# A change to a kernel

A Trainium2 kernel in Tile. Each change is traced through the code before it is run; then its result is given, and at the end why.

## The inputs

The reference program's inputs, by name, type and shape:

~~~text
x: float32 [3125, 256]
src: int32 [53125]
dst: int32 [53125]
edge_type_16: int32 [53125]
edge_weight: float32 [53125]
L0_gnn_thetas: float32 [3, 256, 256]
L0_gnn_phis: float32 [3, 256, 256]
L0_gnn_gammas: float32 [3, 256]
L0_gnn_betas: float32 [3, 256]
L1_gnn_basis1: float32 [8, 256, 256]
L1_gnn_att1: float32 [16, 8]
L1_gnn_root1: float32 [256, 256]
L1_gnn_bias1: float32 [256]
L1_gnn_ln1_g: float32 [256]
L1_gnn_ln1_b: float32 [256]
L1_gnn_basis2: float32 [8, 256, 256]
L1_gnn_att2: float32 [16, 8]
L1_gnn_root2: float32 [256, 256]
L1_gnn_bias2: float32 [256]
L1_gnn_ln2_g: float32 [256]
L1_gnn_ln2_b: float32 [256]
L2_gnn_W: float32 [256, 256]
L2_gnn_b: float32 [256]
L3_gnn_Wqkv: float32 [256, 768]
L3_gnn_bqkv: float32 [768]
L3_gnn_ln_attn_g: float32 [256]
L3_gnn_ln_attn_b: float32 [256]
L3_gnn_ln_res_g: float32 [256]
L3_gnn_ln_res_b: float32 [256]
L3_gnn_W_in: float32 [256, 1024]
L3_gnn_b_in: float32 [1024]
L3_gnn_W_out: float32 [1024, 256]
L3_gnn_b_out: float32 [256]
~~~

## The kernel

This version passes the check below. Parts that the changes do not touch are left out, as marked.

~~~python
from contextlib import ExitStack
import numpy as np
import concourse.bass as bass
import concourse.tile as tile
from concourse import mybir
from concourse._compat import with_exitstack
F32 = mybir.dt.float32
BF = mybir.dt.bfloat16
I32 = mybir.dt.int32
AF = mybir.ActivationFunctionType
OP = mybir.AluOpType
AX = mybir.AxisListType
PSUM = bass.MemoryType.PSUM
DRAM = bass.MemoryType.DRAM
N = 3125
E = 53125
D = 256
T = 25
KS = [42, 24, 22, 21, 20, 20, 19, 18, 18, 17, 17, 17, 16, 16, 15, 15, 14, 14, 14, 13, 13, 12, 11, 10, 9]
NRS = [128] * 24 + [53]
SO = [sum(KS[:j]) for j in range(T)]
S = sum(KS)
EP, EC = 125, 425
PADF = 48
EPS = 1e-5
KP = [k + 1 for k in KS]
def windows(kp, nr):
    nch = -(-nr * kp // 128)
    win = []
    for c in range(nch):
        n0 = 128 * c // kp
        n1 = min((128 * c + 127) // kp, nr - 1)
        win.append((n0, n1))
    return win
WIN = [windows(KP[j], NRS[j]) for j in range(T)]
NCH = [len(w) for w in WIN]
WID = [max(b - a + 1 for a, b in w) for w in WIN]
CO = [sum(NCH[:j]) for j in range(T)]
SC = sum(NCH)
# ... lines 40 to 44 left out
MTOT = _o
def emask_np():
    m = np.zeros((128, MTOT), np.float32)
    for j in range(T):
        kp, o, w = KP[j], MOFF[(KP[j], NRS[j])], WID[j]
        for c, (n0, n1) in enumerate(WIN[j]):
            for e in range(128):
                n = (128 * c + e) // kp
                if n <= n1:
                    m[e, o + c * w + n - n0] = 1.0
    return m
def extra():
    return {"emask": emask_np()}
ORD3 = [22, 0] + list(range(1, 22)) + [23, 24]
def bc(t, free, off=0, parts=None):
    a = t if isinstance(t, bass.AP) else t[:]
    p = list(a.ap[0])
    if parts is not None:
        p = [p[0], parts]
    return bass.AP(tensor=a.tensor, offset=a.offset + off, ap=[p] + [list(f) for f in free])
class Kern:
    def __init__(self, tc, ins, out, stop=None):
        self.tc, self.nc, self.i, self.out, self.stop = tc, tc.nc, ins, out, stop
        self.done = False
    def gather(self, out, table, idx, axis=0):
        self.nc.gpsimd.indirect_dma_start(
            out=out, out_offset=None, in_=table,
            in_offset=bass.IndirectOffsetOnAxis(ap=idx, axis=axis))
    def run(self):
        with ExitStack() as ctx:
            self.top(ctx)
    def top(self, ctx):
        tc, nc = self.tc, self.nc
        self.cst = ctx.enter_context(tc.tile_pool(name="cst", bufs=1))
        self.dr = ctx.enter_context(tc.tile_pool(name="dr", bufs=1, space=DRAM))
        self.constants()
        self.pos = self.cst.tile([128, S], I32, name="pos_nm")
        self.mask = self.cst.tile([128, S], F32, name="mask_nm")
        self.nperm = self.cst.tile([128, T], I32, name="nperm")
        self.nf = self.cst.tile([128, T], F32, name="nf")
        self.key = self.cst.tile([128, T], F32, name="keyp")
        self.flg = self.cst.tile([128, 2 * T + 5], F32, name="flg")
        nc.vector.memset(self.flg, 0.0)
        self.idxb = self.cst.tile([128, T], I32, name="idxb")
        self.etab = self.dr.tile([(2 * PADF + E) * 3], F32, name="etab")
        self.tabs = [self.dr.tile([T * 128, 257 if l == 0 else 256], F32, name=f"ptab{l}") for l in range(3)]
        self.x1t = self.dr.tile([T * 128, 256], F32, name="x1t")
        self.h1t = self.dr.tile([T * 128, 256], F32, name="h1t")
        self.yt = self.dr.tile([T * 128, 256], F32, name="yt")
        self.qvt = self.dr.tile([T * 128, 512], F32, name="qvt")
        self.kt = self.dr.tile([T * 128, 256], F32, name="kt")
        self.fl = [self.dr.tile([3, 128 * KP[j]], F32, name=f"fl{j}") for j in range(T)]
        self.xpc = ExitStack()
        xpp = self.xpc.enter_context(tc.tile_pool(name="xpp", bufs=1, side="right"))
        self.xp = [xpp.tile([128, D], F32, name=f"xp{j}") for j in range(T)]
        with ExitStack() as c0:
            self.xT = c0.enter_context(tc.tile_pool(name="xTp", bufs=1, side="right")).tile([128, 2, T * 128], F32, name="xT")
            with ExitStack() as c1:
# ... lines 103 to 105 left out
                ep = c0.enter_context(tc.tile_pool(name="em", bufs=1, side="right"))
                self.coef = ep.tile([128, SC, 16], F32, name="coef")
                self.emi = ep.tile([128, SC], I32, name="emi")
# ... lines 109 to 123 left out
        bad = self.cst.tile([1, 1], I32, name="bad")
        with tc.tile_pool(name="fin", bufs=1) as fp, tc.tile_pool(name="finp", bufs=1, space=PSUM) as fpp:
            fs = fp.tile([128, 1], F32, name="fs")
            nc.vector.tensor_reduce(fs, self.flg, AX.X, OP.add)
            ps = fpp.tile([1, 1], F32, name="fps")
# ... lines 129 to 134 left out
    def dump(self, tiles, key):
        if self.stop != key:
            return False
        for j in range(T):
            nr = NRS[j]
            self.scatter(tiles[j][:nr], j)
        self.done = True
        return True
    def scatter(self, src, j):
        nr = NRS[j]
        self.nc.gpsimd.indirect_dma_start(
            out=self.out, out_offset=bass.IndirectOffsetOnAxis(ap=self.nperm[:nr, j:j + 1], axis=0),
            in_=src, in_offset=None)
    def constants(self):
        nc, cst = self.nc, self.cst
        it = cst.tile([128, 128], I32, name="it_pf")
        nc.gpsimd.iota(it, pattern=[[1, 128]], base=0, channel_multiplier=-1)
        self.ident = cst.tile([128, 128], F32, name="ident")
        nc.vector.tensor_scalar(self.ident, it, 0.0, None, OP.is_equal)
        self.uincl = cst.tile([128, 128], F32, name="uincl")
        nc.vector.tensor_scalar(self.uincl, it, 0.0, None, OP.is_ge)
        self.ustr = cst.tile([128, 128], F32, name="ustr")
        nc.vector.tensor_scalar(self.ustr, it, 0.0, None, OP.is_gt)
        self.ltstr = cst.tile([64, 64], F32, name="ltstr")
        nc.vector.tensor_scalar(self.ltstr, it[:64, :64], 0.0, None, OP.is_lt)
        self.sh64 = cst.tile([64, 128], F32, name="sh64")
        nc.vector.tensor_scalar(self.sh64, it[:64, :], 64.0, None, OP.is_equal)
        self.ones = cst.tile([128, 128], F32, name="ones")
        nc.vector.memset(self.ones, 1.0)
        self.ioc = cst.tile([128, 128], F32, name="ioc")
        nc.gpsimd.iota(self.ioc, pattern=[[1, 128]], base=0, channel_multiplier=0,
                       allow_small_or_imprecise_dtypes=True)
        self.iocb = cst.tile([128, 128], BF, name="iocb")
        nc.vector.tensor_copy(self.iocb, self.ioc)
        self.iop = cst.tile([128, 1], F32, name="iop")
        nc.gpsimd.iota(self.iop, pattern=[[0, 1]], base=0, channel_multiplier=1,
                       allow_small_or_imprecise_dtypes=True)
        self.kcb = cst.tile([128, T], F32, name="kcb")
        for j in range(T):
            nc.vector.memset(self.kcb[:, j:j + 1], float((PADF - KS[j] - 1) * 3))
        self.real = cst.tile([128, T], F32, name="real")
        nc.vector.memset(self.real, 1.0)
        nc.vector.tensor_scalar(self.real[:, T - 1:T], self.iop, 53.0, None, OP.is_lt)
    def wL0(self, ctx):
        nc, tc = self.nc, self.tc
        wp = ctx.enter_context(tc.tile_pool(name="w0", bufs=1))
        self.w0 = [wp.tile([128, 2, 512], F32, name=f"w0_{l}") for l in range(3)]
        self.gam = wp.tile([128, 3, 2], F32, name="gam")
        self.bet = wp.tile([128, 3, 2], F32, name="bet")
# ... lines 184 to 186 left out
        with tc.tile_pool(name="w0l", bufs=2) as lp, tc.tile_pool(name="w0p", bufs=2, space=PSUM) as pp:
            for l in range(3):
                th = lp.tile([128, 2, 256], F32, name="th")
                ph = lp.tile([128, 2, 256], F32, name="ph")
# ... lines 191 to 193 left out
                for s, w in enumerate((th, ph)):
                    ps = pp.tile([128, 2, 256], F32, name="wps")
# ... lines 196 to 199 left out
    def pre(self, ctx):
        nc, tc = self.nc, self.tc
        p = ctx.enter_context(tc.tile_pool(name="pre", bufs=1))
        pp = ctx.enter_context(tc.tile_pool(name="prep", bufs=2, space=PSUM))
        p2 = ctx.enter_context(tc.tile_pool(name="prep2", bufs=2, space=PSUM))
        dsti = p.tile([EP, EC + 1], I32, name="dsti")
        nc.vector.memset(dsti[:, EC:EC + 1], -1)
        nc.sync.dma_start(dsti[:, :EC], self.i["dst"].rearrange("(p c) -> p c", p=EP))
        raw = p.tile([EP, 3, EC], I32, name="raw")
# ... lines 209 to 212 left out
        for c in range(T):
            nc.scalar.dma_start(self.xp[c][:NRS[c]], xi[c * 128:c * 128 + NRS[c]])
        lo_i = p.tile([EP, EC + 1], I32, name="lo_i")
        lob = p.tile([EP, EC + 1], BF, name="lob")
        hib = p.tile([EP, EC + 1], BF, name="hib")
# ... lines 218 to 222 left out
        hp = hctx.enter_context(tc.tile_pool(name="hist", bufs=1))
        ohl = hp.tile([EP, 64, EC + 1], BF, name="ohl")
        ohh = hp.tile([EP, 49, EC + 1], BF, name="ohh")
# ... lines 226 to 229 left out
        tabi = p.tile([EP, EC, 3], F32, name="tabi")
# ... lines 231 to 233 left out
        zt = p.tile([1, PADF * 3], F32, name="zt")
# ... lines 235 to 239 left out
        for c in range(T):
            nr = NRS[c]
            tp = p2.tile([128, 2, 128], F32, name="tp")
            for k in range(2):
                nc.tensor.transpose(tp[:, k, :nr], self.xp[c][:nr, k * 128:(k + 1) * 128], self.ident[:nr, :nr])
            nc.scalar.copy(xTo[:, :, c * 128:c * 128 + nr], tp[:, :, :nr])
        cps = pp.tile([64, 49], F32, name="cps", tag="sm")
        for c in range(EC):
            nc.tensor.matmul(cps, ohl[:, :, c], ohh[:, :, c], start=(c == 0), stop=(c == EC - 1))
        c64 = p.tile([64, 49], F32, name="c64")
        nc.vector.tensor_copy(c64, cps)
        hctx.close()
        pl = ctx.enter_context(tc.tile_pool(name="prel", bufs=1))
        pt = pl.tile([128, T, 257], F32, name="pt")
        for c in range(T):
            nr = NRS[c]
            pq = p2.tile([128, 256], F32, name="pq")
            for k in range(2):
                nc.tensor.matmul(pq[:nr], xTo[:, k, c * 128:c * 128 + nr], self.w0[0][:, k, :256], start=(k == 0), stop=(k == 1))
            nc.scalar.copy(pt[:nr, c, :256], pq[:nr])
        cp = pp.tile([128, T], F32, name="cp", tag="sm")
        nc.tensor.matmul(cp, self.ident[:64, :], bc(c64, [[2, 25]]), start=True, stop=False)
        nc.tensor.matmul(cp[:, :24], self.sh64, bc(c64, [[2, 24]], off=1), start=False, stop=True)
        cnt = p.tile([128, T], F32, name="cnt")
        nc.vector.tensor_copy(cnt, cp)
        cum = p.tile([128, T], F32, name="cum")
# ... lines 266 to 268 left out
        ep = pp.tile([128, T], F32, name="ep", tag="sm")
        nc.tensor.matmul(ep, self.uincl, cnt, start=True, stop=False)
        nc.tensor.matmul(ep, self.ones, cum, start=False, stop=True)
        epi = p.tile([128, T], I32, name="epi")
        nc.vector.tensor_copy(epi, ep)
        pay = p.tile([128, T, 5], BF, name="pay")
        e0 = p.tile([128, T], I32, name="e0")
# ... lines 276 to 281 left out
        kb = p.tile([128, T], F32, name="kb")
# ... lines 283 to 285 left out
        oh = pl.tile([128, T, 64], BF, name="ohk")
        nc.vector.tensor_tensor(oh, bc(pay, [[5, T], [0, 64]], off=2), bc(self.iocb, [[0, T], [1, 64]]), OP.is_equal)
        ce = p.tile([128, T + 1, 64], BF, name="ce")
# ... lines 289 to 291 left out
        rr = p.tile([128, 64], F32, name="rr")
        nc.vector.tensor_copy(rr, ce[:, T])
        tk = pp.tile([64, 1], F32, name="tk", tag="sm")
        nc.tensor.matmul(tk, rr, self.ones[:, 0:1], start=True, stop=True)
        tb = p.tile([64, 128], F32, name="tb")
        nc.vector.tensor_copy(tb, bc(tk, [[0, 128]]))
        bp = pp.tile([128, 64], F32, name="bp", tag="sm")
        nc.tensor.matmul(bp, self.ustr, rr, start=True, stop=False)
        nc.tensor.matmul(bp, tb, self.ltstr, start=False, stop=True)
        b_s = p.tile([128, 64], F32, name="b_s")
        nc.vector.tensor_copy(b_s, bp)
        w = p.tile([128, T, 64], F32, name="w")
        nc.vector.tensor_tensor(w, ce[:, :T], bc(b_s, [[0, T], [1, 64]]), OP.add)
        nc.vector.tensor_tensor(w, w, oh, OP.mult)
        posf = p.tile([128, T], F32, name="posf")
        nc.vector.tensor_reduce(posf, w, AX.X, OP.add)
        nc.vector.tensor_copy(pt[:, :, 256], posf)
        posi = p.tile([128, T], I32, name="posi")
        nc.vector.tensor_copy(posi, posf)
        pli = p.tile([128, T], I32, name="pli")
        plo = p.tile([128, T], F32, name="plo")
        phb = p.tile([128, T], BF, name="phb")
        nc.vector.tensor_scalar(pli, posi, 127, None, OP.bitwise_and)
        nc.vector.tensor_copy(plo, pli)
        phi_ = p.tile([128, T], I32, name="phi")
        nc.vector.tensor_scalar(phi_, posi, 7, None, OP.arith_shift_right)
        nc.vector.tensor_copy(phb, phi_)
        ohj = p.tile([128, T, T], BF, name="ohj")
        nc.vector.tensor_tensor(ohj, bc(phb, [[1, T], [0, T]]), bc(self.iocb, [[0, T], [1, T]]), OP.is_equal)
        mvp = p.tile([128, T, 5, T], BF, name="mvp")
        nc.vector.tensor_tensor(mvp, bc(ohj, [[T, T], [0, 5], [1, T]]), bc(pay, [[5, T], [1, 5], [0, T]]), OP.mult)
        ohr = p.tile([128, T, 128], BF, name="ohr")
        ip = pp.tile([128, 5, T], F32, name="ip", tag="sm")
# ... lines 325 to 327 left out
        ip_s = p.tile([128, 5, T], F32, name="ip_s")
        nc.vector.tensor_copy(ip_s, ip)
        ef = p.tile([128, T], F32, name="ef")
# ... lines 331 to 339 left out
    def spawn(self, gen):
        self.pend.append(gen)
    def tick(self, n=1):
        for _ in range(n):
            for g in list(self.pend):
                try:
                    next(g)
                except StopIteration:
                    self.pend.remove(g)
    def drain(self):
        while self.pend:
            self.tick()
    def L0(self, ctx):
        nc, tc = self.nc, self.tc
        bp = ctx.enter_context(tc.tile_pool(name="l0b", bufs=3))
        gp = ctx.enter_context(tc.tile_pool(name="l0g", bufs=9))
        wk = ctx.enter_context(tc.tile_pool(name="l0w", bufs=2))
        st = ctx.enter_context(tc.tile_pool(name="l0s", bufs=1))
        pq_ = ctx.enter_context(tc.tile_pool(name="l0pq", bufs=2, space=PSUM))
        tp_ = ctx.enter_context(tc.tile_pool(name="l0tp", bufs=2, space=PSUM))
        pp_ = ctx.enter_context(tc.tile_pool(name="l0pp", bufs=3, space=PSUM))
        ep = ctx.enter_context(tc.tile_pool(name="emp", bufs=2))
        eps_ = ctx.enter_context(tc.tile_pool(name="emps", bufs=1, space=PSUM))
        self.pend = []
        blks, sels, fls = {}, {}, {}
        att = st.tile([16, 16], F32, name="att")
        nc.scalar.dma_start(att[:, :8], self.i["L1_gnn_att1"])
        nc.scalar.dma_start(att[:, 8:], self.i["L1_gnn_att2"])
        is15 = st.tile([16, 1], F32, name="is15")
        nc.vector.tensor_scalar(is15, self.iop[:16], 15.0, None, OP.is_equal)
        def checks():
            f = self.flg
            kc = st.tile([128, T], F32, name="kc")
            nc.vector.scalar_tensor_tensor(kc, self.key, 3.0, self.kcb, OP.mult, OP.add)
            nc.vector.tensor_scalar(f[:, T:2 * T], kc, float(3 * PADF), None, OP.is_gt)
            with tc.tile_pool(name="chk", bufs=1) as cp:
                sd = cp.tile([EP, 3, EC], I32, name="c_sd")
# ... lines 377 to 381 left out
                t = cp.tile([EP, EC], F32, name="c_t")
                nc.vector.tensor_tensor(t, sd[:, 2], sd[:, 1], OP.is_lt)
                nc.vector.tensor_reduce(f[:EP, 2 * T:2 * T + 1], t, AX.X, OP.add)
                a = cp.tile([EP, 2, EC], I32, name="c_a")
                q = cp.tile([EP, 2, EC], I32, name="c_q")
                g = cp.tile([EP, 2, EC], I32, name="c_g")
                w = cp.tile([EP, 2, EC], F32, name="c_w")
                v = t
                r = cp.tile([EP, 4], F32, name="c_r")
                ri = cp.tile([EP, 2, 4], I32, name="c_ri")
                rf = cp.tile([EP, 8], F32, name="c_rf")
# ... lines 393 to 408 left out
                ps = tp_.tile([128, 2, 128], F32, name="tp")
# ... lines 410 to 413 left out
        def fetch(j):
            K, nr = KS[j], NRS[j]
            blk = bp.tile([128, KS[0] + 1, 3], F32, name="blk")
            tot = (2 * PADF + E) * 3
# ... lines 418 to 422 left out
            d = bp.tile([128, KS[0]], F32, name="dsel")
            sel = bp.tile([128, KS[0]], I32, name="sel")
# ... lines 425 to 427 left out
        def fetch2(j):
            K, nr, blk = KS[j], NRS[j], blks[j]
            nc.vector.tensor_tensor(self.flg[:nr, j:j + 1], blk[:nr, K:K + 1, 0], self.nf[:nr, j:j + 1], OP.not_equal)
            fl = bp.tile([128, 3, KP[0]], F32, name="fl")
            if nr < 128:
                nc.vector.memset(fl, 0.0)
            nc.vector.tensor_scalar(fl[:nr, 0, K:K + 1], self.iop[:nr], float(128 * j), None, OP.add)
            nc.vector.tensor_copy(fl[:nr, 1, :K + 1], blk[:nr, :K + 1, 1])
            nc.vector.tensor_tensor(fl[:nr, 2, :K], blk[:nr, :K, 2], self.mask[:nr, SO[j]:SO[j] + K], OP.mult)
            nc.vector.tensor_copy(fl[:nr, 2, K:K + 1], blk[:nr, K:K + 1, 2])
            fls[j] = fl
        def fetch_x(j):
            nr = NRS[j]
            self.gather(self.xp[j][:nr], self.i["x"], self.nperm[:nr, j:j + 1])
            yield
            yield
            tp = tp_.tile([128, 2, 128], F32, name="tp")
            for k in range(2):
                nc.tensor.transpose(tp[:, k, :nr], self.xp[j][:nr, k * 128:(k + 1) * 128], self.ident[:nr, :nr])
            yield
            nc.scalar.copy(self.xT[:, :, j * 128:j * 128 + nr], tp[:, :, :nr])
        def emprep(j):
            kp, nch, nr = KP[j], NCH[j], NRS[j]
            fl = self.fl[j]
            ema = ep.tile([KP[0], 128], F32, name="ema")
# ... lines 453 to 455 left out
            ps = eps_.tile([128, 512], F32, name="emps")
# ... lines 457 to 459 left out
            for c0 in range(0, nch, 8):
                g = min(8, nch - c0)
                et = ep.tile([16, 1024], F32, name="et16")
                ew = ep.tile([16, 1024], F32, name="ew16")
# ... lines 464 to 472 left out
                ps = eps_.tile([128, 512], F32, name="emps")
# ... lines 474 to 476 left out
        def epil(l, j, acc, stat):
            K, nr = KS[j], NRS[j]
            pq = pq_.tile([128, 512], F32, name="pq")
            for k in range(2):
# ... lines 481 to 487 left out
            tp = tp_.tile([128, 2, 128], F32, name="tp")
# ... lines 489 to 494 left out
        def x1gen(j):
            nr = NRS[j]
            tp = tp_.tile([128, 2, 128], F32, name="tp")
            for k in range(2):
                nc.tensor.transpose(tp[:nr, k, :], self.xT[:, k, j * 128:j * 128 + nr], self.ident)
            yield
            u = wk.tile([128, 256], F32, name="ptl", bufs=4)
            nc.vector.tensor_tensor(u[:nr], tp[:nr].rearrange("p a b -> p (a b)"), self.xp[j][:nr], OP.add)
            yield from self.ln(wk, u[:nr], self.xp[j][:nr], nr)
            nc.sync.dma_start(self.x1t[j * 128:j * 128 + nr], self.xp[j][:nr])
            yield
            yield from self.tr(tp_, self.xp[j], self.xT[:, :, j * 128:j * 128 + nr], nr)
        for l in range(3):
            stat = st.tile([128, 2, T, 6], F32, name=f"stat{l}")
            rl = 257 if l == 0 else 256
            if l == 0:
                fetch(0)
                fetch(1)
            for j in range(T):
                K, nr = KS[j], NRS[j]
                if l == 0:
                    if j + 2 < T:
# ... lines 517 to 521 left out
                acc = wk.tile([128, 4, 256], F32, name="acc", bufs=3)
                prev = None
                for ci, k0 in enumerate(range(0, K, 4)):
                    g = min(4, K - k0)
                    t = gp.tile([128, 4, 257], F32, name="g")
# ... lines 527 to 547 left out
            mv = st.tile([128, 2, 2], F32, name=f"mv{l}")
            for k in range(2):
                nc.vector.bn_aggr(mv[:, k], stat[:, k].rearrange("p a b -> p (a b)"))
            sc = st.tile([128, 2, 2], F32, name=f"sc{l}")
            ve = st.tile([128, 2], F32, name=f"ve{l}")
# ... lines 553 to 558 left out
            for c0 in range(0, N, 512):
# ... lines 560 to 562 left out
                for j in range(c0 // 128, (c1 + 127) // 128):
                    nr = NRS[j]
                    if l < 2:
                        pq = pp_.tile([128, 256], F32, name="pp")
                        for k in range(2):
                            nc.tensor.matmul(pq[:nr], self.xT[:, k, j * 128:j * 128 + nr], self.w0[l + 1][:, k, :256], start=(k == 0), stop=(k == 1))
                        ptl = wk.tile([128, 256], F32, name="ptl", bufs=4)
# ... lines 570 to 576 left out
    def ln(self, pool, u, out, nr):
        nc = self.nc
        st = pool.tile([128, 6], F32, name="ln_st", bufs=4)
        mv = pool.tile([128, 2], F32, name="ln_mv", bufs=4)
        rs = pool.tile([128, 1], F32, name="ln_rs", bufs=4)
        nc.vector.bn_stats(st[:nr], u)
        nc.vector.bn_aggr(mv[:nr], st[:nr])
        nc.vector.tensor_scalar(rs[:nr], mv[:nr, 1:2], EPS, None, OP.add)
        nc.scalar.activation(rs[:nr], rs[:nr], AF.Sqrt)
        yield
        nc.vector.reciprocal(rs[:nr], rs[:nr])
        nc.vector.tensor_scalar(out, u, mv[:nr, 0:1], rs[:nr], OP.subtract, OP.mult)
    def tr(self, psp, src, dst, nr, name="tp"):
        nc = self.nc
        tp = psp.tile([128, 2, 128], F32, name=name)
        for k in range(2):
            nc.tensor.transpose(tp[:, k, :nr], src[:nr, k * 128:(k + 1) * 128], self.ident[:nr, :nr])
        yield
        nc.scalar.copy(dst, tp[:, :, :nr])
    def lnf(self, *a):
        for _ in self.ln(*a):
            pass
    def bcl(self, pool, name, ap):
        t = pool.tile([128, ap.shape[0]], F32, name=name)
        self.nc.scalar.dma_start(t, ap.partition_broadcast(128))
        return t
    def L1(self, ctx):
        nc, tc = self.nc, self.tc
        wp = ctx.enter_context(tc.tile_pool(name="l1w", bufs=1))
        em = wp.tile([128, MTOT], F32, name="emask")
        nc.scalar.dma_start(em, self.i["emask"])
        basis, root, bias, lg, lb = [], [], [], [], []
        for li in (1, 2):
            b = wp.tile([128, 8, 2, 256], F32, name=f"basis{li}")
            nc.scalar.dma_start(b, self.i[f"L1_gnn_basis{li}"].rearrange("b (k p) o -> p b k o", p=128))
            basis.append(b)
            r = wp.tile([128, 2, 256], F32, name=f"root{li}")
# ... lines 614 to 617 left out
            bi = wp.tile([1, 256], F32, name=f"bias{li}")
# ... lines 619 to 622 left out
        w2 = wp.tile([128, 2, 256], F32, name="w2")
        nc.scalar.dma_start(w2, self.i["L2_gnn_W"].rearrange("(k p) o -> p k o", p=128))
        rc = wp.tile([128, T], F32, name="rc")
        nc.vector.tensor_scalar(rc, self.key, 1.0, None, OP.add)
        self.dinv = self.cst.tile([128, T], F32, name="dinv")
# ... lines 628 to 630 left out
        gp = ctx.enter_context(tc.tile_pool(name="l1g", bufs=24))
        wk = ctx.enter_context(tc.tile_pool(name="l1k", bufs=2))
        zp_ = ctx.enter_context(tc.tile_pool(name="l1z", bufs=2, space=PSUM))
        yp_ = ctx.enter_context(tc.tile_pool(name="l1y", bufs=1, space=PSUM))
        mvw = max(NCH[j] * WID[j] * 8 for j in range(T))
        def epil(li, j, zt, zs, halves):
            nr = NRS[j]
            q = len(halves) - 1
            self.evac(zs, zt, halves, q)
            y2 = yp_.tile([128, 256], F32, name="y2")
# ... lines 641 to 644 left out
            yp = yp_.tile([128, 256], F32, name="yp")
# ... lines 646 to 651 left out
            t = wk.tile([128, 256], F32, name="t")
            nc.scalar.activation(t[:nr], yp[:nr], AF.Copy, scale=rc[:nr, j:j + 1])
            u = wk.tile([128, 256], F32, name="u")
# ... lines 655 to 658 left out
            if li == 0:
                hh = wk.tile([128, 256], F32, name="hh")
# ... lines 661 to 664 left out
            else:
# ... lines 666 to 668 left out
                xt = wk.tile([128, 2, 128], F32, name="xt")
                yield from self.tr(yp_, self.xp[j], xt[:, :, :nr], nr)
                yw = yp_.tile([128, 256], F32, name="yw")
# ... lines 672 to 674 left out
                hh = wk.tile([128, 256], F32, name="hh")
                nc.scalar.activation(hh[:nr], yw[:nr], AF.Copy, scale=self.dinv[:nr, j:j + 1])
                nc.sync.dma_start(self.yt[j * 128:j * 128 + nr], hh[:nr])
        for li in range(2):
            table = (self.x1t, self.h1t)[li]
            for j in range(T):
                K, kp, nr, nch, wd = KS[j], KP[j], NRS[j], NCH[j], WID[j]
                mv = wk.tile([128, mvw], F32, name="mv")
                o = MOFF[(kp, nr)]
                nc.vector.tensor_tensor(
                    mv[:, :nch * wd * 8].rearrange("p (c w b) -> p c w b", c=nch, w=wd),
                    bc(em, [[wd, nch], [1, wd], [0, 8]], off=o),
                    bc(self.coef, [[16, nch], [0, wd], [1, 8]], off=CO[j] * 16 + li * 8), OP.mult)
                halves = [(0, min(nr, 64))] + ([(64, nr)] if nr > 64 else [])
                zt = [zp_.tile([128, 2, 512], F32, name="z") for _ in halves]
                first = [True, True]
                zs = wk.tile([128, 2, 8, 128], F32, name="zs")
                done = 0
                for c in range(nch):
                    g = gp.tile([128, 256], F32, name="gx")
                    self.gather(g, table[:N], self.emi[:, CO[j] + c:CO[j] + c + 1])
                    n0, n1 = WIN[j][c]
                    for q, (a, b) in enumerate(halves):
# ... lines 698 to 705 left out
                        first[q] = False
                    if done == 0 and len(halves) == 2 and n1 >= 64 and (c + 1 == nch or WIN[j][c + 1][0] >= 64):
                        self.evac(zs, zt, halves, 0)
                        done = 1
                    if c % 2 == 1 or kp < 16:
                        self.tick()
                self.spawn(epil(li, j, zt, zs, halves))
            self.drain()
        self.dump(self.xp, "x2")
    def evac(self, zs, zt, halves, q):
        a, b = halves[q]
        for h in range(2):
            self.nc.scalar.copy(zs[:, h, :, a:b], bc(zt[q], [[1, 8], [8, b - a]], off=h * 512))
    def L23(self, ctx):
        nc, tc = self.nc, self.tc
        wp = ctx.enter_context(tc.tile_pool(name="l3w", bufs=1))
        b2 = self.bcl(wp, "b2", self.i["L2_gnn_b"])
        wq = wp.tile([128, 2, 768], F32, name="wq")
        win = wp.tile([128, 2, 1024], F32, name="win")
        wout = wp.tile([128, 8, 256], F32, name="wout")
        bq = wp.tile([1, 768], F32, name="bq")
        bi = wp.tile([128, 8], F32, name="bi")
        bo = wp.tile([1, 256], F32, name="bo")
        gb = wp.tile([128, 4, 2], F32, name="gb")
# ... lines 730 to 741 left out
        with tc.tile_pool(name="l3wp", bufs=1, space=PSUM) as pp:
            ps = pp.tile([1, 768], F32, name="wps")
# ... lines 744 to 748 left out
            ps = pp.tile([128, 8], F32, name="bps")
# ... lines 750 to 753 left out
            for k in range(2):
                nc.vector.tensor_scalar(wq[:, k, :256], wq[:, k, :256], gb[:, 0, k:k + 1], 1.0 / 16.0, OP.mult, OP.mult)
                nc.vector.tensor_scalar(wq[:, k, 256:], wq[:, k, 256:], gb[:, 0, k:k + 1], None, OP.mult)
                nc.vector.tensor_scalar(win[:, k], win[:, k], gb[:, 2, k:k + 1], None, OP.mult)
        self.pend = []
        with ExitStack() as c1:
            gp = c1.enter_context(tc.tile_pool(name="l2g", bufs=10))
            wk = c1.enter_context(tc.tile_pool(name="l2k", bufs=3))
            pp = c1.enter_context(tc.tile_pool(name="l2p", bufs=2, space=PSUM))
            def epil2(j, acc):
                nr = NRS[j]
                u = wk.tile([128, 256], F32, name="u")
                nc.vector.scalar_tensor_tensor(u[:nr], acc[:nr], self.dinv[:nr, j:j + 1], b2[:nr], OP.mult, OP.add)
                nc.vector.scalar_tensor_tensor(u[:nr], u[:nr], 0.0, self.xp[j][:nr], OP.max, OP.add)
                yield from self.ln(wk, u[:nr], self.xp[j][:nr], nr)
                h = wk.tile([128, 256], F32, name="h")
                yield from self.ln(wk, self.xp[j][:nr], h[:nr], nr)
                yield
                ht = wk.tile([128, 2, 128], F32, name="ht")
                yield from self.tr(pp, h, ht[:, :, :nr], nr)
                qp = pp.tile([128, 768], F32, name="qp")
# ... lines 775 to 779 left out
                qs = wk.tile([128, 768], F32, name="qs")
# ... lines 781 to 784 left out
            for j in range(T):
                K, nr = KS[j], NRS[j]
                acc = wk.tile([128, 256], F32, name="acc", bufs=4)
                nc.sync.dma_start(acc[:nr], self.yt[j * 128:j * 128 + nr])
                nc.vector.tensor_scalar(acc[:nr], acc[:nr], 2.0, None, OP.mult)
                for k0 in range(0, K, 4):
                    g = gp.tile([128, 4, 256], F32, name="g2")
                    for k in range(min(4, K - k0)):
                        s = SO[j] + k0 + k
                        self.gather(g[:nr, k], self.yt[:N], self.pos[:nr, s:s + 1])
                        nc.vector.scalar_tensor_tensor(acc[:nr], g[:nr, k], self.mask[:nr, s:s + 1], acc[:nr], OP.mult, OP.add)
                    self.tick()
                self.spawn(epil2(j, acc))
            self.drain()
            if self.dump(self.xp, "x3"):
                return
        gp = ctx.enter_context(tc.tile_pool(name="l3g", bufs=12))
        wk = ctx.enter_context(tc.tile_pool(name="l3k", bufs=2))
        pp = ctx.enter_context(tc.tile_pool(name="l3p", bufs=1, space=PSUM))
        def lna(u, out, nr):
            st = wk.tile([128, 6], F32, name="la_st", bufs=4)
            mv = wk.tile([128, 2], F32, name="la_mv", bufs=4)
            rs = wk.tile([128, 2], F32, name="la_rs", bufs=4)
            nc.vector.bn_stats(st[:nr], u)
            nc.vector.bn_aggr(mv[:nr], st[:nr])
            nc.vector.tensor_scalar(rs[:nr, 0:1], mv[:nr, 1:2], EPS, None, OP.add)
            nc.scalar.activation(rs[:nr, 0:1], rs[:nr, 0:1], AF.Sqrt)
            yield
            nc.vector.reciprocal(rs[:nr, 0:1], rs[:nr, 0:1])
            nc.vector.scalar_tensor_tensor(rs[:nr, 1:2], mv[:nr, 0:1], -1.0, rs[:nr, 0:1], OP.mult, OP.mult)
            yield
            nc.scalar.activation(out, u, AF.Identity, bias=rs[:nr, 1:2], scale=rs[:nr, 0:1])
        def score(g, kk, k0, gn, sc, nr):
            pr = wk.tile([128, 4, 256], F32, name="pr", bufs=5)
            nc.vector.tensor_tensor(pr[:nr, :gn], g[:nr, :gn, :256], bc(kk, [[0, gn], [1, 256]], parts=nr), OP.mult)
            nc.vector.tensor_reduce(sc[:nr, k0:k0 + gn], pr[:nr, :gn].rearrange("p g (h d) -> p g h d", d=32), AX.X, OP.add)
        def epil3(j, sc, mb, groups):
            K, nr = KS[j], NRS[j]
            nc.vector.tensor_tensor(sc[:nr, 1:K + 1], sc[:nr, 1:K + 1], bc(mb, [[1, K], [0, 8]], parts=nr), OP.add)
            m = wk.tile([128, 3, 8], F32, name="m")
            nc.vector.tensor_reduce(m[:nr, 0], sc[:nr, :K + 1].rearrange("p k h -> p h k"), AX.X, OP.max)
            nc.vector.tensor_tensor(sc[:nr, :K + 1], sc[:nr, :K + 1], bc(m, [[0, K + 1], [1, 8]], parts=nr), OP.subtract)
            nc.scalar.activation(sc[:nr, :K + 1], sc[:nr, :K + 1], AF.Exp)
            yield
            nc.vector.tensor_reduce(m[:nr, 1], sc[:nr, :K + 1].rearrange("p k h -> p h k"), AX.X, OP.add)
            nc.vector.reciprocal(m[:nr, 2], m[:nr, 1])
            ap_ = pp.tile([128, 256], F32, name="ap", bufs=2)
            for gi, (g, k0, gn) in enumerate(groups):
                pr = wk.tile([128, 4, 256], F32, name="pr", bufs=5)
                nc.vector.tensor_tensor(pr[:nr, :gn].rearrange("p g (h d) -> p g h d", d=32),
                                        bc(g, [[512, gn], [32, 8], [1, 32]], off=256, parts=nr),
                                        bc(sc, [[8, gn], [1, 8], [0, 32]], off=k0 * 8, parts=nr), OP.mult)
                for k in range(gn):
                    nc.tensor.matmul(ap_[:nr], self.ident[:nr, :nr], pr[:nr, k], start=(k0 + k == 0), stop=(k0 + k == K))
                if gi % 2 == 1:
                    yield
            yield
            xx = wk.tile([128, 256], F32, name="xx", bufs=3)
            nc.vector.tensor_tensor(xx[:nr].rearrange("p (h d) -> p h d", d=32), ap_[:nr].rearrange("p (h d) -> p h d", d=32),
                                    bc(m, [[1, 8], [0, 32]], off=16, parts=nr), OP.mult)
            nc.vector.tensor_tensor(xx[:nr], xx[:nr], self.xp[j][:nr], OP.add)
            y = wk.tile([128, 256], F32, name="y", bufs=3)
            yield from lna(xx[:nr], y[:nr], nr)
            yield
            yt = wk.tile([128, 2, 128], F32, name="yt")
            yield from self.tr(pp, y, yt[:, :, :nr], nr)
            hp = pp.tile([128, 8, 128], F32, name="hp")
            gt = wk.tile([128, 8, 128], F32, name="gt")
            for f in range(8):
                for k in range(2):
                    nc.tensor.matmul(hp[:, f, :nr], win[:, k, f * 128:(f + 1) * 128], yt[:, k, :nr], start=(k == 0), stop=(k == 1))
                if f == 3:
                    yield
            yield
            for f in range(8):
                nc.scalar.activation(gt[:, f, :nr], hp[:, f, :nr], AF.Gelu, bias=bi[:, f:f + 1])
            yield
            op = pp.tile([128, 256], F32, name="op")
            nc.tensor.matmul(op[:nr], self.ones[0:1, :nr], bo, start=True, stop=False)
            nc.tensor.matmul(op[:nr], self.ident[:nr, :nr], self.xp[j][:nr], start=False, stop=False)
            for f in range(8):
                nc.tensor.matmul(op[:nr], gt[:, f, :nr], wout[:, f], start=False, stop=(f == 7))
            yield
            nc.vector.tensor_tensor(xx[:nr], op[:nr], xx[:nr], OP.add)
            fo = wk.tile([128, 256], F32, name="fo")
            yield from lna(xx[:nr], fo[:nr], nr)
            yield
            self.scatter(fo[:nr], j)
        for j in ORD3:
            K, nr = KS[j], NRS[j]
            kk = wk.tile([128, 256], F32, name="kk", bufs=3)
            nc.sync.dma_start(kk[:nr], self.kt[j * 128:j * 128 + nr])
            mb = wk.tile([128, KS[0]], F32, name="mb", bufs=3)
            nc.vector.tensor_scalar(mb[:nr, :K], self.mask[:nr, SO[j]:SO[j] + K], 1e30, -1e30, OP.mult, OP.add)
            sc = wk.tile([128, KP[0], 8], F32, name="sc", bufs=3)
            groups = []
            for k0 in range(0, K + 1, 4):
                gn = min(4, K + 1 - k0)
                g = gp.tile([128, 4, 512], F32, name="g3")
                for k in range(gn):
# ... lines 885 to 888 left out
                    self.gather(g[:nr, k], self.qvt[:N], self.pos[:nr, s:s + 1])
                groups.append((g, k0, gn))
                score(g, kk, k0, gn, sc, nr)
                self.tick(2 if K > 14 else 3)
            self.spawn(epil3(j, sc, mb, groups))
        self.drain()
    def slow(self, ctx):
        nc, tc = self.nc, self.tc
        P, C = EP, EC
        NT = 25
        big = ctx.enter_context(tc.tile_pool(name="sb", bufs=1))
        edst = big.tile([P, 4, C], I32, name="s_e")
# ... lines 901 to 904 left out
        efl = big.tile([P, 2, C], F32, name="s_f")
        nc.vector.tensor_copy(efl[:, 0], edst[:, 1])
        nc.sync.dma_start(efl[:, 1], self.i["edge_weight"].rearrange("(p c) -> p c", p=P))
        xs = big.tile([P, NT, 256], F32, name="s_x")
        nc.sync.dma_start(xs, self.i["x"].rearrange("(t p) d -> p t d", p=P))
        dr = ctx.enter_context(tc.tile_pool(name="sdr", bufs=1, space=DRAM))
        tab = dr.tile([N, 256], F32, name="s_tab")
        htab = dr.tile([N, 4096], F32, name="s_h")
        qvt = dr.tile([N, 768], F32, name="s_qkv")
        scd = dr.tile([E, 8], F32, name="s_sc")
        mtd = dr.tile([N, 8], F32, name="s_m")
        ps2 = ctx.enter_context(tc.tile_pool(name="sps", bufs=2, space=PSUM))
        sm = ctx.enter_context(tc.tile_pool(name="ssm", bufs=2))
        dinv = big.tile([P, NT], F32, name="s_dinv")
        cnt = big.tile([P, NT], F32, name="s_cnt")
        def trn(src, dst):
            tp = ps2.tile([128, 2, 128], F32, name="s_tp")
            for k in range(2):
                nc.tensor.transpose(tp[:, k, :P], src[:, k * 128:(k + 1) * 128], self.ident[:P, :P])
            nc.scalar.copy(dst, tp[:, :, :P])
        def segsum(acc, width, build):
            with tc.tile_pool(name="sgg", bufs=2) as g, tc.tile_pool(name="sg1", bufs=1) as g1:
                io = g1.tile([P, N], F32, name="s_io")
                nc.gpsimd.iota(io, pattern=[[1, N]], base=0, channel_multiplier=0, allow_small_or_imprecise_dtypes=True)
                nc.vector.memset(acc, 0.0)
                with tc.For_i(0, C, 1) as c:
                    ix = g.tile([P, 4], I32, name="s_ix")
                    nc.vector.tensor_copy(ix.rearrange("p (a b) -> p a b", b=1), edst[:, :, bass.ds(c, 1)])
                    fx = g.tile([P, 2], F32, name="s_fx")
                    nc.vector.tensor_copy(fx.rearrange("p (a b) -> p a b", b=1), efl[:, :, bass.ds(c, 1)])
                    msg = g.tile([P, width], F32, name="s_msg")
                    build(g, c, ix, fx, msg)
                    oh = g.tile([P, N], F32, name="s_oh")
                    nc.vector.tensor_scalar(oh, io, fx[:, 0:1], None, OP.is_equal)
                    for t in range(NT):
                        ps = ps2.tile([P, width], F32, name="s_ps")
                        nc.tensor.matmul(ps, oh[:, t * P:(t + 1) * P], msg, start=True, stop=True)
                        nc.vector.tensor_tensor(acc[:, t], acc[:, t], ps, OP.add)
        with tc.tile_pool(name="sl0", bufs=1) as b0:
            with ExitStack() as c1:
                self.wL0(c1)
                hT = b0.tile([128, 2, N], F32, name="s_hT")
                pT = b0.tile([128, 2, N], F32, name="s_pT")
                qT = b0.tile([128, 2, N], F32, name="s_qT")
                aT = b0.tile([128, 2, N], F32, name="s_aT")
                for t in range(NT):
                    trn(xs[:, t], hT[:, :, t * P:(t + 1) * P])
                for l in range(3):
                    for c0 in range(0, N, 512):
                        c1_ = min(c0 + 512, N)
                        for w, dst in enumerate((pT, qT)):
                            for o in range(2):
                                ps = ps2.tile([128, 512], F32, name="s_ps")
# ... lines 958 to 962 left out
                    with tc.For_i(0, E, P) as i:
                        sd = sm.tile([1, 2, P], I32, name="s_sd")
# ... lines 965 to 972 left out
                    stt = sm.tile([128, 2, 7, 6], F32, name="s_st")
                    mv = sm.tile([128, 2, 2], F32, name="s_mv")
                    sc = sm.tile([128, 3, 2], F32, name="s_sc2")
# ... lines 976 to 987 left out
            for t in range(NT):
                tp = ps2.tile([128, 2, 128], F32, name="s_tp")
# ... lines 990 to 993 left out
        big2 = ctx.enter_context(tc.tile_pool(name="sb2", bufs=1))
        hs = big2.tile([P, NT, 256], F32, name="s_hs")
        acc = big2.tile([P, NT, 264], F32, name="s_acc")
        with tc.tile_pool(name="sl1", bufs=1) as b1:
            nc.vector.tensor_copy(hs, xs)
            for li in (1, 2):
                with tc.tile_pool(name="sl1w", bufs=1) as bw, tc.tile_pool(name="sl1k", bufs=1) as bk:
                    bas = bw.tile([128, 8, 2, 256], F32, name="s_bas")
                    nc.sync.dma_start(bas, self.i[f"L1_gnn_basis{li}"].rearrange("b (k p) o -> p b k o", p=128))
                    attb = bw.tile([128, 128], F32, name="s_att")
                    nc.sync.dma_start(attb, self.i[f"L1_gnn_att{li}"].rearrange("r b -> (r b)").partition_broadcast(128))
                    wr = bw.tile([128, 2, 16, 256], F32, name="s_wr")
# ... lines 1006 to 1009 left out
                    for t in range(NT):
                        ht = bk.tile([128, 2, P], F32, name="s_ht")
                        trn(hs[:, t], ht)
                        ho = bk.tile([P, 4096], F32, name="s_ho")
                        for r in range(0, 16, 2):
                            ps = ps2.tile([128, 512], F32, name="s_ps")
# ... lines 1016 to 1019 left out
                def bm(g, c, ix, fx, msg):
                    gx = g.tile([P, 256], F32, name="s_gx")
                    self.gather(gx, htab.rearrange("n (r d) -> (n r) d", r=16), ix[:, 3:4])
                    nc.vector.tensor_scalar(msg[:, :256], gx, fx[:, 1:2], None, OP.mult)
                    nc.vector.memset(msg[:, 256:257], 1.0)
                segsum(acc[:, :, :257], 257, bm)
                with tc.tile_pool(name="sl1p", bufs=1) as bw, tc.tile_pool(name="sl1q", bufs=2) as bk:
                    root = bw.tile([128, 2, 256], F32, name="s_root")
# ... lines 1028 to 1035 left out
                    for t in range(NT):
                        o15 = bk.tile([P, 256], F32, name="s_o15")
                        nc.sync.dma_start(o15, htab[t * P:(t + 1) * P, 15 * 256:])
                        ht = bk.tile([128, 2, P], F32, name="s_ht")
                        trn(hs[:, t], ht)
                        ps = ps2.tile([128, 512], F32, name="s_ps")
# ... lines 1042 to 1055 left out
        def gather_tab(g, c, ix, fx, msg):
            self.gather(msg, tab[:], ix[:, 0:1])
        with tc.tile_pool(name="sl2", bufs=1) as bw, tc.tile_pool(name="sl2k", bufs=2) as bk:
            w2 = bw.tile([128, 2, 256], F32, name="s_w2")
            nc.sync.dma_start(w2, self.i["L2_gnn_W"].rearrange("(k p) o -> p k o", p=128))
            b2 = self.bcl(bw, "s_b2", self.i["L2_gnn_b"])
            for t in range(NT):
                ht = bk.tile([128, 2, P], F32, name="s_ht")
                trn(xs[:, t], ht)
                ps = ps2.tile([128, 512], F32, name="s_ps")
# ... lines 1066 to 1070 left out
            for t in range(NT):
                u = bk.tile([P, 256], F32, name="s_u")
# ... lines 1073 to 1076 left out
        with tc.tile_pool(name="sl3", bufs=1) as bw, tc.tile_pool(name="sl3k", bufs=2) as bk:
            wq = bw.tile([128, 2, 768], F32, name="s_wq")
# ... lines 1079 to 1082 left out
            for t in range(NT):
                h = bk.tile([P, 256], F32, name="s_u")
# ... lines 1085 to 1087 left out
                ht = bk.tile([128, 2, P], F32, name="s_ht")
                trn(h, ht)
                qk = bk.tile([P, 768], F32, name="s_qk")
                for a, b in ((0, 512), (512, 768)):
                    ps = ps2.tile([128, 512], F32, name="s_ps")
# ... lines 1093 to 1098 left out
            with tc.For_i(0, C, 1) as c:
                ix = sm.tile([P, 2], I32, name="s_ix2")
                nc.vector.tensor_copy(ix.rearrange("p (a b) -> p a b", b=1), edst[:, :2, bass.ds(c, 1)])
                gs = bk.tile([P, 768], F32, name="s_gs")
                gd = bk.tile([P, 768], F32, name="s_gd")
# ... lines 1104 to 1106 left out
                sc = sm.tile([P, 8], F32, name="s_s8")
                nc.vector.tensor_reduce(sc, gs[:, :256].rearrange("p (h d) -> p h d", d=32), AX.X, OP.add)
                nc.sync.dma_start(scv[:, bass.ds(c, 1), :], sc.rearrange("p (a b) -> p a b", a=1))
            with tc.tile_pool(name="s_m1", bufs=1) as mp:
                mt = mp.tile([8, N], F32, name="s_mt")
                nc.vector.memset(mt, -3e38)
                with tc.For_i(0, E, P) as i:
                    sd = sm.tile([1, 2, P], I32, name="s_sd")
                    nc.sync.dma_start(sd[:, 1], self.i["dst"][bass.ds(i, P)].rearrange("(a b) -> a b", a=1))
                    sr = sm.tile([P, 8], F32, name="s_sr")
                    nc.sync.dma_start(sr, scd[bass.ds(i, P), :])
                    tp = ps2.tile([128, 2, 128], F32, name="s_tp")
                    nc.tensor.transpose(tp[:8, 0, :P], sr, self.ident[:P, :P])
                    st = sm.tile([8, P], F32, name="s_sT")
# ... lines 1121 to 1124 left out
                for t in range(NT):
                    tp = ps2.tile([128, 2, 128], F32, name="s_tp")
                    nc.tensor.transpose(tp[:P, 0, :8], mt[:, t * P:(t + 1) * P], self.ident[:8, :8])
                    sr = sm.tile([P, 8], F32, name="s_sr")
                    nc.vector.tensor_copy(sr, tp[:P, 0, :8])
                    nc.sync.dma_start(mtd[t * P:(t + 1) * P], sr)
            def bm3(g, c, ix, fx, msg):
                gx = g.tile([P, 768], F32, name="s_g3")
                self.gather(gx, qvt[:], ix[:, 0:1])
                gm = g.tile([P, 8], F32, name="s_gm")
                self.gather(gm, mtd[:], ix[:, 1:2])
                sc = g.tile([P, 8], F32, name="s_s9")
                nc.sync.dma_start(sc.rearrange("p (a b) -> p a b", a=1), scv[:, bass.ds(c, 1), :])
                nc.vector.tensor_tensor(sc, sc, gm, OP.subtract)
                nc.scalar.activation(msg[:, 256:], sc, AF.Exp)
                nc.vector.tensor_tensor(msg[:, :256].rearrange("p (h d) -> p h d", d=32),
                                        gx[:, 512:].rearrange("p (h d) -> p h d", d=32),
                                        bc(msg, [[1, 8], [0, 32]], off=256), OP.mult)
            segsum(acc, 264, bm3)
        with tc.tile_pool(name="sl4", bufs=1) as bw, tc.tile_pool(name="sl4k", bufs=2) as bk:
# ... lines 1145 to 1147 left out
            win = bw.tile([128, 2, 1024], F32, name="s_win")
            nc.sync.dma_start(win, self.i["L3_gnn_W_in"].rearrange("(k p) o -> p k o", p=128))
            wout = bw.tile([128, 8, 256], F32, name="s_wout")
            nc.sync.dma_start(wout, self.i["L3_gnn_W_out"].rearrange("(k p) o -> p k o", p=128))
            bi = bw.tile([128, 8], F32, name="s_bi")
            with nc.allow_non_contiguous_dma(reason="small"):
                nc.sync.dma_start(bi, self.i["L3_gnn_b_in"].rearrange("(k p) -> p k", p=128))
            for t in range(NT):
                rs = bk.tile([P, 8], F32, name="s_rs")
                nc.vector.tensor_scalar(rs, acc[:, t, 256:], 1e-30, None, OP.max)
                nc.vector.reciprocal(rs, rs)
                xx = bk.tile([P, 256], F32, name="s_xx")
# ... lines 1160 to 1162 left out
                y = bk.tile([P, 256], F32, name="s_y")
# ... lines 1164 to 1168 left out
                yt = bk.tile([128, 2, P], F32, name="s_yt")
                trn(y, yt)
                gt = bk.tile([128, 8, P], F32, name="s_gt")
                for f in range(8):
                    ps = ps2.tile([128, 512], F32, name="s_ps")
# ... lines 1174 to 1176 left out
                ps = ps2.tile([128, 512], F32, name="s_ps")
# ... lines 1178 to 1182 left out
def emit(tc, ins, out, stop=None):
    Kern(tc, ins, out, stop).run()
_INS = ['x', 'src', 'dst', 'edge_type_16', 'edge_weight', 'L0_gnn_thetas', 'L0_gnn_phis', 'L0_gnn_gammas',
# ... lines 1186 to 1189 left out
def kernel(**inputs):
# ... lines 1191 to 1194 left out
    for name in _INS + ["emask"]:
        a = np.ascontiguousarray(inputs[name]) if name != "emask" else emask_np()
        arrays[f"in_{name}_dram"] = a
        args[name] = nc.dram_tensor(f"in_{name}_dram", a.shape, mybir.dt.from_np(a.dtype), kind="ExternalInput").ap()
    out = nc.dram_tensor("out_0_dram", (N, D), F32, kind="ExternalOutput").ap()
# ... lines 1200 to 1204 left out
~~~

## The check

Each version is built for the chip and then run in the instruction-level simulator with its race detector on. The run must end, and the outputs must be finite and agree with the reference within bounds. A version can fail by a data race, a semaphore race, a deadlock, NaN or inf, wrong values, a read of memory that it has not written, or a refusal by the build. The simulator fills memory that was never written with NaN and refuses most reads of bytes that still belong to an earlier tile. Tile gives a tile its slot at its first write; tiles of one tag take their slots in the order in which the code first writes them, while other ready work may be reordered; a deadlock over slots is found when the kernel is built.

## Change 1, to the kernel above

~~~diff
--- before.py
+++ after.py
@@ -339,13 +339,14 @@
         nc.scalar.dma_start(t0[3072:3125], pt[:53, 24])
     def spawn(self, gen):
         self.pend.append(gen)
-    def tick(self, n=1):
+    def tick(self, n=1, pend=None):
+        pend = self.pend if pend is None else pend
         for _ in range(n):
-            for g in list(self.pend):
+            for g in list(pend):
                 try:
                     next(g)
                 except StopIteration:
-                    self.pend.remove(g)
+                    pend.remove(g)
     def drain(self):
         while self.pend:
             self.tick()
@@ -798,6 +799,8 @@
             self.drain()
             if self.dump(self.xp, "x3"):
                 return
+        self.pend2 = []
+        self.vd = self.vg = 0
         gp = ctx.enter_context(tc.tile_pool(name="l3g", bufs=12))
         wk = ctx.enter_context(tc.tile_pool(name="l3k", bufs=2))
         pp = ctx.enter_context(tc.tile_pool(name="l3p", bufs=1, space=PSUM))
@@ -821,10 +824,12 @@
         def epil3(j, sc, mb, groups):
             K, nr = KS[j], NRS[j]
             nc.vector.tensor_tensor(sc[:nr, 1:K + 1], sc[:nr, 1:K + 1], bc(mb, [[1, K], [0, 8]], parts=nr), OP.add)
-            m = wk.tile([128, 3, 8], F32, name="m")
+            m = wk.tile([128, 3, 8], F32, name="m", bufs=4)
             nc.vector.tensor_reduce(m[:nr, 0], sc[:nr, :K + 1].rearrange("p k h -> p h k"), AX.X, OP.max)
             nc.vector.tensor_tensor(sc[:nr, :K + 1], sc[:nr, :K + 1], bc(m, [[0, K + 1], [1, 8]], parts=nr), OP.subtract)
             nc.scalar.activation(sc[:nr, :K + 1], sc[:nr, :K + 1], AF.Exp)
+            yield
+            yield
             yield
             nc.vector.tensor_reduce(m[:nr, 1], sc[:nr, :K + 1].rearrange("p k h -> p h k"), AX.X, OP.add)
             nc.vector.reciprocal(m[:nr, 2], m[:nr, 1])
@@ -836,8 +841,11 @@
                                         bc(sc, [[8, gn], [1, 8], [0, 32]], off=k0 * 8, parts=nr), OP.mult)
                 for k in range(gn):
                     nc.tensor.matmul(ap_[:nr], self.ident[:nr, :nr], pr[:nr, k], start=(k0 + k == 0), stop=(k0 + k == K))
-                if gi % 2 == 1:
-                    yield
+                self.vd += 1
+                yield
+            self.pend2.append(post3(j, ap_, m))
+        def post3(j, ap_, m):
+            nr = NRS[j]
             yield
             xx = wk.tile([128, 256], F32, name="xx", bufs=3)
             nc.vector.tensor_tensor(xx[:nr].rearrange("p (h d) -> p h d", d=32), ap_[:nr].rearrange("p (h d) -> p h d", d=32),
@@ -845,6 +853,7 @@
             nc.vector.tensor_tensor(xx[:nr], xx[:nr], self.xp[j][:nr], OP.add)
             y = wk.tile([128, 256], F32, name="y", bufs=3)
             yield from lna(xx[:nr], y[:nr], nr)
+            yield
             yield
             yt = wk.tile([128, 2, 128], F32, name="yt")
             yield from self.tr(pp, y, yt[:, :, :nr], nr)
@@ -880,6 +889,9 @@
             groups = []
             for k0 in range(0, K + 1, 4):
                 gn = min(4, K + 1 - k0)
+                while self.vg - self.vd >= 12:
+                    self.tick(1)
+                self.vg += 1
                 g = gp.tile([128, 4, 512], F32, name="g3")
                 for k in range(gn):
                     if k0 + k == 0:
@@ -889,9 +901,12 @@
                     self.gather(g[:nr, k], self.qvt[:N], self.pos[:nr, s:s + 1])
                 groups.append((g, k0, gn))
                 score(g, kk, k0, gn, sc, nr)
-                self.tick(2 if K > 14 else 3)
+                self.tick(2)
+                self.tick(1 if K > 14 else 2, self.pend2)
             self.spawn(epil3(j, sc, mb, groups))
-        self.drain()
+        while self.pend or self.pend2:
+            self.tick(2)
+            self.tick(1, self.pend2)
     def slow(self, ctx):
         nc, tc = self.nc, self.tc
         P, C = EP, EC
~~~

### Trace

1. The diff, hunk by hunk.
 - `tick` gains `pend=None`, so any generator list can be advanced. Host-side code only.
 - `self.pend2 = []` and `self.vd = self.vg = 0` are set before the l3 pools.
 - `epil3`: tag `m` goes from 2 to 4 buffers; two more `yield`s after the Exp; one `yield` per group, not per two; `self.vd += 1` per group; then `self.pend2.append(post3(j, ap_, m))`.
 - `post3` takes the tail (tags `xx`, `y`, `la_*`, `yt`, `tp`, `hp`, `gt`, `op`, `fo`), with one more `yield` after the first `lna`.
 - Main loop: `while self.vg - self.vd >= 12: self.tick(1)` before each `g3`; two `pend` ticks and one or two `pend2` ticks per group.
 - The end loops until both lists are empty.

2. Names. `self.pend2`, `self.vd` and `self.vg` are set before the first `epil3` runs. `post3` is defined in the same scope before the first tick. `lna`, `wk`, `pp`, `win`, `bi`, `bo` and `wout` are closures of L23. `nr` is recomputed from `NRS[j]`; `K` is not used in `post3`. `tick` iterates over a copy, `list(pend)`, and removes from the list it was given, so an append to `pend2` from within a `pend` tick is safe.

3. Space. `m` is 96 bytes per partition, so two more buffers are a few hundred bytes at most. PSUM pool `l3p`: `ap` 2 banks, `tp` 1, `hp` 4096 bytes = 2, `op` 1, which is 6 of 8, as before.

4. Can the guard spin for ever in Python? It needs `vg - vd >= 12` with nothing in `pend` to raise `vd`. Groups per j are ceil(KP/4): 3 for j=22, 11 for j=0, 7 for j=1, then 6,6,6,6, 5 for j=6..13, 4 for j=14..21, and 3,3. At a guard, the current j has at most 10 groups issued, so 12 outstanding means an older `epil3` is pending, and each tick moves it on. It ends. The final loop ends too: every generator is finite, and `pend2` is refilled only from `pend`.

5. Is the slot order of `g3` safe? `score` writes a `pr` tile for a new `g`; if that `g` waited on an old group whose `epil3` `pr` came later in the code, the `pr` order would close a cycle.
 First trips: j=22 leaves vg=3; its `epil3` consumes on ticks 4, 5, 6, so vd=3 within j=0. After j=0, vg=14.
 j=1: at group 0 the difference is 11, so the group is issued and 12 are held. Two ticks pass. At group 1 it is 12; the guard runs ticks 3 and 4, and tick 4 emits group 0 of j=0 and sets vd=4. Then 11 are held and the twelfth is taken. By group 2, vg=16 and vd=6.
 Middle: 6 held plus at most two or three new ones, never 12.
 `vd` rises after the multiply that reads `g` is emitted, so at each new `g` no more than 11 earlier ones lack their last reader in the code.

6. Does `pr` stall through `ap`? An `epil3` `pr` is freed by its matmuls into `ap_`, which has 2 slots; `ap_` is now freed by `xx` in `post3`, on the slower list. `post3` takes no `pr`, `g3` or `sc` slot, so nothing it waits on depends on a later `pr`. In numbers: `epil3` ends on tick n+4 for n groups, and `post3` reads `ap_` on its second tick. For j=6 the `post3` starts in group 5 of j=7 and reads in group 1 of j=8; the third `ap` (j=8) is first written in group 2 of j=9. Two slots suffice, and `m` with four does as well.

7. `sc`, 3 slots: j's last reader is its last group. The tightest stretch, 4-group and 3-group j's, gives 6 to 8 ticks per j against 7 to 8 needed, so `epil3` finishes before the third following j writes `sc`. `mb` is read on the first tick; `kk` is read by `score` in its own j.

8. Within `post3`, could the tags cross? Its ticks: 1 nothing; 2 `xx` and first `lna`; 4 `y`; 6 transposes; 7 and 8 `hp`; 9 gelu; 10 `op`; 11 second `lna`; 13 `fo`; 14 scatter. Tags used once go oldest first. `la_st`, `la_mv` and `la_rs` are used twice. Suspicion: `xx` has 3 slots and is held from tick 2 to tick 13. If the fourth `post3`, D, wrote its first `la_st` in code before A's second, D's `bn_stats` would wait on D's `xx`, that on A's last activation, and that on A's second `la_rs`, ordered behind D's: a slot deadlock. D must start at least 9 `pend2` ticks after A.

9. Count starts in `pend2` ticks. j=22 at 4, j=0 at 18 (its tick 15 falls in the last group of j=1, the guard's two ticks included), j=1 at 24, then 29, 35, 41, 47, 52, 57 and so on by 5 to j=12 at 82.
 j=13 needs 9 ticks and j=14's main loop gives 8, so it starts at 87; j=14 at 90; j=15, with j=16's K=14 giving two `pend2` ticks per group, at 97; j=16 at 105.
 Smallest span of three starts: j=11 at 77 to j=14 at 90, which is 13. Steady part: 15. At the start, 4 to 29.
 At the tail, with b the count before j=21: j=20 starts at b+7, j=21 at b+15, j=23 at b+21 and j=24 at b+24, so 17. All exceed 9, so A's second `lna` is in the code before D's first. The cycle does not form.

10. Single-slot PSUM tags: `hp` is written on ticks 7 and 8 and read on 9, `op` on 10 and 11, `tp` on 6 and 7. Starts are at least 3 apart, so none even overlap in code order. Tile generates the waits, and two live tiles do not share a bank.

11. Values. `ap_` still starts at `k0 + k == 0` and stops at `k0 + k == K`, and is read only after the loop. The per-group `yield` lets other matmuls run between its groups, but in other banks; the Trainium skill states that a `first_mm` matmul clears bits only in its own bank and quadrants. `m[:, 2]` (`off=16`) is written before `post3` is appended. `xp[j]` is only read here. Every `post3` runs to its scatter, so all rows are written.

12. Weighing. No fault was found. The riskiest change is moving the tail to a slower list, which lets `xx` and the twice-used `la_*` tags cross; the tick count of step 9 closes it, and `while self.vg - self.vd >= 12` closes the one over `g3` and `pr`. The forecast is that the check passes; the residue is the builder's slot handling under the new interleaving.

Verdict before the run: it passes the check (chance of passing: 88 in 100).

### Result

The version passed the check.

## Why change 1 passed

A near version deadlocked:

~~~text
DeadlockException: Deadlock detected!
Tile g3_21263 (needed by I-21266, InstDMACopy from kernel.py::70) is waiting for a slot of tag 'g3' (without tag= or offset=, a tile's tag is its name) of pool 'l3g' (bufs=12); all of that tag's slots are held by g3_20971, g3_20990, g3_21027, g3_21054, g3_21073, g3_21093, g3_21128, g3_21163, g3_21190, g3_21210, g3_21226, g3_21244.
Tile kk_21857 (needed by I-21858, InstDMACopy from kernel.py::879) is waiting for a slot of tag 'kk' (without tag= or offset=, a tile's tag is its name) of pool 'l3k' (bufs=3); all of that tag's slots are held by kk_21239, kk_21436, kk_21650.
[cut]
~~~

From that version to this one (the hunks that bear on the fault; 2 others are left out):

~~~diff
--- before.py
+++ after.py
@@ -799,4 +800,6 @@
             if self.dump(self.xp, "x3"):
                 return
+        self.pend2 = []
+        self.vd = self.vg = 0
         gp = ctx.enter_context(tc.tile_pool(name="l3g", bufs=12))
         wk = ctx.enter_context(tc.tile_pool(name="l3k", bufs=2))
@@ -828,4 +831,5 @@
             yield
             yield
+            yield
             nc.vector.tensor_reduce(m[:nr, 1], sc[:nr, :K + 1].rearrange("p k h -> p h k"), AX.X, OP.add)
             nc.vector.reciprocal(m[:nr, 2], m[:nr, 1])
@@ -838,7 +842,9 @@
                 for k in range(gn):
                     nc.tensor.matmul(ap_[:nr], self.ident[:nr, :nr], pr[:nr, k], start=(k0 + k == 0), stop=(k0 + k == K))
-                if gi % 2 == 1:
-                    yield
-            yield
+                self.vd += 1
+                yield
+            self.pend2.append(post3(j, ap_, m))
+        def post3(j, ap_, m):
+            nr = NRS[j]
             yield
             xx = wk.tile([128, 256], F32, name="xx", bufs=3)
@@ -884,4 +890,7 @@
             for k0 in range(0, K + 1, 4):
                 gn = min(4, K + 1 - k0)
+                while self.vg - self.vd >= 12:
+                    self.tick(1)
+                self.vg += 1
                 g = gp.tile([128, 4, 512], F32, name="g3")
                 for k in range(gn):
~~~

The weakest place is the `g3` ring when j=1 follows j=0. `while self.vg - self.vd >= 12: self.tick(1)` keeps it right: `self.vd += 1` follows each group's last read, so every new `g` has a free slot promised by earlier code.

The near version lacked the guard. Its message names twelve holders: eleven of them precede `kk_21239`, which are j=0's groups, and `g3_21244` is j=1's first. The waiting `g3_21263` is j=1's second. If the near version's tick line, which is left out, is the original's `self.tick(2 if K > 14 else 3)`, `epil3(0)` has had two ticks after j=1's first group, and with two yields after the Exp its first multiply comes on tick 3, behind this gather in the code. That multiply writes a `pr`, and the `score` of the waiting group has the earlier `pr`; this link is likely, since the printed message does not name `pr`. `kk_21857` waits downstream.

Here there are three yields, so the first multiply is on tick 4. At j=1's second group the counts are vg=15, vd=3, so the guard runs ticks 3 and 4, vd becomes 4, and a slot is due. The original kernel had one yield: tick 2 already multiplied two groups.

The rule, same-tag first writes in code order with a slot held until its last reader, is Tile's; the full ring is in the message.

On a chip. No chip run of this version is shown, and a pass in the simulator leaves that open.

The trace in hindsight. Step 5 decided it: its vg=14, then 15 against vd=3, the guard's ticks 3 and 4, and vg=16, vd=6 afterwards all recount, and the near version's message shows exactly that spot failing without the guard. The "6 held" at the end of step 5 is one short for j=2, which begins with 7 held (vg=21, vd=14) and peaks at 9, still below 12. The start counts of step 9 recount as well: 77 for j=11, 90 for j=14, a span of 13, and 17 at the tail. The pass settles the doubts over `xx` with the `la_*` tags, over `ap` and over `sc`. None of the steps that decide rests on a left-out line.

To carry over. When a generator-scheduled kernel gains yields before the last read of a ring-buffered tile, count the tiles issued but not yet given their last reader in code order at each new allocation, especially where a long block is followed by the next one. A guard must tick until that count is below `bufs`.
